# A change to a kernel

A Trainium2 kernel in raw Bass. Each change is traced through the code before it is run; then its result is given, and at the end why.

## The inputs

From the reference program:

~~~python
kernel_name = 'mk_cond_seq_d2_seqx_r2_d5aec8'
~~~

The reference program's inputs, by name, type and shape:

~~~text
x: float32 [2, 2048, 512]
cond_1024: float32 [2, 512]
mask_BxSxSx11_ik0: int32 [2, 2048, 2048, 11]
L0_cond_W_self: float32 [512, 1024]
L0_cond_b_self: float32 [512]
L0_cond_w_bias: float32 [11]
L0_cond_b_bias: float32 []
L0_cond_Wq: float32 [2, 512, 512]
L0_cond_bq: float32 [2, 512]
L0_cond_Wk: float32 [2, 512, 512]
L0_cond_bk: float32 [2, 512]
L0_cond_Wout: float32 [2, 16, 32, 512]
L0_cond_bout: float32 [2, 512]
L1_cond_Wqkv: float32 [512, 1536]
L1_cond_bqkv: float32 [1536]
L1_cond_Wproj: float32 [512, 512]
L1_cond_bproj: float32 [512]
L1_cond_W1: float32 [512, 2048]
L1_cond_b1: float32 [2048]
L1_cond_W2: float32 [2048, 512]
L1_cond_b2: float32 [512]
L1_cond_Wt: float32 [512, 3072]
L1_cond_bt: float32 [3072]
L1_cond_g1: float32 [512]
L1_cond_be1: float32 [512]
L1_cond_g2: float32 [512]
L1_cond_be2: float32 [512]
~~~

## The kernel

This version passes the check below. Parts that the changes do not touch are left out, as marked.

~~~python
import concourse.bass as bass
from concourse import mybir
from contextlib import ExitStack
import numpy as np
F32 = mybir.dt.float32
F32R = mybir.dt.float32r
I32 = mybir.dt.int32
ALU = mybir.AluOpType
ACT = mybir.ActivationFunctionType
AX = mybir.AxisListType
P = 128
B = 2
S = 2048
# ... lines 14 to 26 left out
EPS = 1e-5
# ... lines 28 to 50 left out
def steps(eng, sem, first=0):
    count = [0]
    def link(ins):
        count[0] += 1
        ins.then_inc(sem, 1)
        eng.wait_ge(sem, first + count[0])
    return link
def raw(ap):
    return ap.bitcast(F32)
class Mem:
    def __init__(self, nc, ctx, tag):
        self.nc, self.ctx, self.tag, self.used = nc, ctx, tag, []
    def sb(self, name, shape, dt=F32, side=None):
        return self.ctx.enter_context(self.nc.sbuf_tensor(f"{self.tag}_{name}", shape, dt, side=side))
    def ps(self, name, shape=(P, 512), dt=F32):
        return self.ctx.enter_context(self.nc.psum_tensor(f"{self.tag}_{name}", list(shape), dt))
    def sem(self, name):
        self.used.append(self.nc.alloc_semaphore(f"{self.tag}_{name}"))
        return self.used[-1]
# ... lines 70 to 72 left out
    def retire(self):
        self.nc.clear_and_free_semaphores(self.used)
        self.nc.all_engine_barrier()
    def sems(self, name, n):
        return [self.sem(f"{name}{i}") for i in range(n)]
def setup_phase(nc, io, keep):
    with ExitStack() as ctx:
# ... lines 80 to 114 left out
        ld_t = m.sems("ld_t", 3)
# ... lines 116 to 124 left out
        dv = m.sem("dv")
# ... lines 126 to 209 left out
        def _(pool):
# ... lines 211 to 220 left out
            for b in range(B):
                pool.wait_ge(w1_ready, B)
                nc.gpsimd.tensor_tensor(LW[:, 1, b, :, 0:D], WsT[:, 0:DC, :], LW[:, 0, b, :, 0:D], ALU.subtract).then_inc(w1_ready, 1)
        @block.vector
        def _(dve):
            link = steps(dve, dv)
            dve.wait_ge(ld_small, 16 * 6)
            dve.wait_ge(e_ready, 1)
            link(nc.vector.tensor_scalar_add(e_cond[:], e_cond[:], 1.0))
            link(nc.vector.reciprocal(e_cond[:], e_cond[:]))
            dve.wait_ge(cleared, 4)
            silu_v = pads[:, SILU:SILU + DC, 0:B]
            nc.vector.tensor_tensor(silu_v, cond_v, e_cond[:].rearrange("p (c b) -> p c b", b=B), ALU.mult).then_inc(silu_ready, 1)
# ... lines 234 to 245 left out
            for j in range(DC):
                cq = pads[:, CQ + j * B:CQ + (j + 1) * B, 0].unsqueeze(2).to_broadcast([P, B, NONGT])
                last = nc.vector.tensor_tensor(qnz[:, j], nz[:].rearrange("p (b m) -> p b m", b=B), cq, ALU.mult)
            link(last)
            for j in range(DC):
                last = nc.vector.scalar_tensor_tensor(sf20[:, j, :, 0:NONGT], turned_a[:, j, B:2 * B, 0:NONGT], col("b_self", j),
                                                      qnz[:, j], ALU.add, ALU.add)
# ... lines 253 to 257 left out
            for d in range(2):
                bk = col("bk", d * DC, DC).unsqueeze(2).unsqueeze(3).to_broadcast([P, DC, B, NONGT])
                last = nc.vector.tensor_tensor(kt[:, d].rearrange("p j (b m) -> p j b m", b=B), turned_k[:, d, :, :, 0:NONGT], bk, ALU.add)
            link(last)
            dve.wait_ge(cleared, 8)
            for r in range(HPC):
                dst = Kblk[r * HD:(r + 1) * HD, :, :, :, r * NONGT:(r + 1) * NONGT].rearrange("p d j b m -> p (d j) b m")
                src = kt[r * HD:(r + 1) * HD].rearrange("p d j (b m) -> p (d j) b m", m=NONGT)
                last = nc.vector.tensor_scalar(dst, src, SCALE, None, ALU.mult)
# ... lines 267 to 277 left out
            nc.vector.tensor_tensor(gates[64:64 + B, 0, :], pb[6][64:64 + B, :], gates[64:64 + B, 0, :], ALU.add).then_inc(gate_ready, 1)
            dve.wait_ge(row_hi, 1)
            nc.vector.tensor_tensor(row_parts[0:64, 1, part(0)], rows_a[0:64, :], row_parts[0:64, 0, part(0)], ALU.subtract)
            dve.wait_ge(row_hi, 2)
            nc.vector.tensor_tensor(row_parts[64:P, 1, part(0)], pb[5][64:P, :], row_parts[64:P, 0, part(0)], ALU.subtract).then_inc(parts_ready, 1)
            for n in (1, 2):
                dve.wait_ge(row_hi, n + 2)
                nc.vector.tensor_tensor(row_parts[:, 1, part(n)], pb[n][:, 0:width(n)], row_parts[:, 0, part(n)], ALU.subtract).then_inc(parts_ready, 1)
            dve.wait_ge(mod_done, 2)
            nc.vector.tensor_copy(mod_rows[1][0:96, :], pb[7][0:96, :]).then_inc(mod_read, 1)
            nc.vector.tensor_tensor(gates[64:64 + B, 1, :], pb[7][64:64 + B, :], gates[64:64 + B, 1, :], ALU.add).then_inc(gate_ready, 1)
            def column(n):
# ... lines 290 to 293 left out
                return nc.vector.tensor_scalar(tp[:, n, :], src, cols[:, bt + ch:bt + ch + 1], None, ALU.add)
            def per_chunk(ap):
                return ap.unsqueeze(2).to_broadcast([P, B, S // 512, DC])
            def modulation(k):
# ... lines 298 to 301 left out
                link(nc.vector.tensor_scalar_add(scale1[:, k], scale, 1.0))
                link(nc.vector.tensor_tensor(moda[:, k], scale1[:, k], g, ALU.mult))
                link(nc.vector.tensor_tensor(modb[:, k], scale1[:, k], be, ALU.mult))
                link(nc.vector.tensor_tensor(modb[:, k], modb[:, k], shift, ALU.add))
# ... lines 306 to 308 left out
            for b in range(B):
                for d in range(2):
                    for ic in range(DC):
                        dve.wait_ge(h_hi, n + 1)
                        at = slice(D + d * HM, D + (d + 1) * HM)
                        nc.vector.tensor_tensor(LW[:, 1, b, ic, at], pb[6 + n % 2][:, 0:HM], LW[:, 0, b, ic, at], ALU.subtract).then_inc(h_lo, 1)
# ... lines 315 to 317 left out
                        if n % 8 == 7:
                            link(last)
# ... lines 320 to 414 left out
def graph_phase(nc, io, keep):
    with ExitStack() as ctx:
        m = Mem(nc, ctx, "gat")
        NT = B * S // P
# ... lines 419 to 427 left out
        mf = [m.sb(f"mf{i}", [P, MW]) for i in range(2)]
        mw = [m.sb(f"mw{i}", [P, MW]) for i in range(2)]
        zeros = m.sb("zeros", [P, 1, 1])
        n4 = [m.sb(f"n4{i}", [P, P], F32R) for i in range(2)]
        count = m.sb("count", [P, 2 * NONGT])
        vb = m.sb("vb", [P, 2 * NONGT])
        neg = m.sb("neg", [P, 2 * NONGT])
        open_ = m.sb("open", [P, 2 * NONGT])
        bias = m.sb("bias", [P, 2 * NONGT])
        aff = m.sb("aff", [P, 2, HM])
        prob = m.sb("prob", [P, 2, HM])
        top = m.sb("top", [P, 2 * H])
        total = m.sb("total", [P, 2 * H])
        wT = m.sb("wT", [GM, 2, DC * P])
        p_aff = m.ps("p_aff", [P, 2, 512])
        p_sf = [m.ps(f"p_sf{i}") for i in range(2)]
        p_wT = m.ps("p_wT", [P, 2, 512])
        p_n = m.ps("p_n")
# ... lines 446 to 452 stand in the diff
        sf_done, w_ready, wT_done, wT_ready, att_done, x1_ready, mask_read, dv, terms = [
            m.sem(x) for x in ("sf_done", "w_ready", "wT_done", "wT_ready", "att_done", "x1_ready", "mask_read", "dv", "terms")]
        NPIECE = DC * 3
# ... lines 456 to 462 stand in the diff
            for t in range(NT):
                body(t, t % 2, t // NB, t % NB)
        def piece(n):
            return n // 3, slice(n % 3 * D, (n % 3 + 1) * D)
        @block.sync
        def _(sp):
            def load(t, s, b, tb):
                sp.dma_start(xT[s][:], xT_v[:, :, b, bass.ds(tb * P, P)]).then_inc(loaded[s], 16)
                sp.dma_start(msk[s][:], io["mask"][bass.ds(t * P, P), :]).then_inc(loaded[s], 16)
            def load_row(t):
                if t >= 5:
                    sp.wait_ge(stored[(t - 5) % 2], (t - 5) // 2 * 16 + 16)
                sp.dma_start(xrow[t % 5][:], io["x"][t * P:(t + 1) * P, :]).then_inc(row_loaded[t % 5], 16)
            def store(t, s):
                sp.wait_ge(x1_ready, t + 1)
                sp.dma_start(io["x1_d"][bass.ds(t * P, P), :], xrow[t % 5][:]).then_inc(stored[s], 16)
            for t in range(2):
                load(t, t, 0, t)
# ... lines 481 to 483 left out
            def body(t, s, b, tb):
# ... lines 485 to 487 left out
                    load(t + 2, s, b, tb + 2)
                elif b + 1 < B:
                    load(t + 2, s, b + 1, tb + 2 - NB)
                if at_least(t, 1):
                    store(t - 1, 1 - s)
                    if t + 3 < NT:
                        load_row(t + 3)
                if W_LOAD <= t < W_LOAD + NPIECE:
                    c, at = piece(t - W_LOAD)
                    sp.dma_start(stage[:, c, at], io["Wqkv"][c * P:(c + 1) * P, at]).then_inc(w_loaded[t - W_LOAD], 16)
                if X_LOAD <= t < X_LOAD + 8:
                    k, nt = divmod(t - X_LOAD, 4)
                    if t == X_LOAD:
                        sp.wait_ge(w_lo, NPIECE)
                        for x in stored:
                            sp.wait_ge(x, 16 * 4)
                    src = io["x1_d"][(k * 4 + nt) * P:(k * 4 + nt + 1) * P, :]
                    sp.dma_start(x_rows[k][:, nt, :], src).then_inc(first_x[k], 16)
# ... lines 506 to 512 stand in the diff
            nc.gpsimd.memset(zeros[:], 0.0).then_inc(ones_ready, 1)
            for k in range(2):
                nc.gpsimd.memset(raw(n4[k][:]), 0.0).then_inc(ones_ready, 1)
            pool.wait_ge(ones_ready, 3)
            def mask_terms(t):
                pool.wait_ge(mask_read, t + 1)
                if t >= 1:
                    pool.wait_ge(sub_ready, t)
                nc.gpsimd.tensor_scalar(open_[:], count[:], 0.0, None, ALU.is_gt).then_inc(terms, 1)
                nc.gpsimd.tensor_scalar(neg[:], count[:], 0.0, NEG, ALU.is_le, ALU.mult).then_inc(terms, 1)
                pool.wait_ge(terms, t * 4 + 2)
                nc.gpsimd.tensor_tensor(neg[:], vb[:], neg[:], ALU.add).then_inc(terms, 1)
                pool.wait_ge(terms, t * 4 + 3)
                nc.gpsimd.tensor_scalar(bias[:], neg[:], keep["bb"][:], None, ALU.add).then_inc(terms, 1)
            def body(t, s, b, tb):
                pool.wait_ge(loaded[s], (t - s) * 16 + 32)
                if at_least(t, 2):
                    pool.wait_ge(sf_done, t - 1)
                if at_least(t, 2):
                    pool.wait_ge(mask_read, t - 1)
                nc.gpsimd.tensor_tensor(xs[s][:, 0], xT[s][:], zeros[:].to_broadcast([P, DC, P]), ALU.add).then_inc(x_part, 1)
                nc.gpsimd.tensor_copy(mf[s][:], msk[s][:]).then_inc(mask_part, 1)
                pool.wait_ge(x_part, t + 1)
                nc.gpsimd.tensor_tensor(xs[s][:, 1], xT[s][:], xs[s][:, 0], ALU.subtract).then_inc(x_split, 1)
                if t >= 1:
                    mask_terms(t - 1)
                pool.wait_ge(mask_part, t + 1)
                nc.gpsimd.tensor_tensor(mw[s][:], mf[s][:], keep["wl_bc"][:], ALU.mult).then_inc(mask_ready, 1)
                if W_LOW <= t < W_LOW + NPIECE:
                    c, at = piece(t - W_LOW)
                    pool.wait_ge(w_hi, t - W_LOW + 1)
                    nc.gpsimd.tensor_tensor(W[:, 1, c, at], stage[:, c, at], W[:, 0, c, at], ALU.subtract).then_inc(w_lo, 1)
            per_batch(pool, body)
            mask_terms(NT - 1)
        @block.scalar
        def _(act):
            def row_sum(t):
                act.wait_ge(row_loaded[t % 5], (t // 5 + 1) * 16)
                if t >= 2:
                    act.wait_ge(n_done, t - 1)
                if t >= 1:
                    act.wait_ge(sums_ready, t)
                nc.scalar.activation(unused[:], xrow[t % 5][:], ACT.Identity, accum_out=sums[t % 2][:]).then_inc(sums_ready, 1)
            row_sum(0)
            row_sum(1)
# ... lines 558 to 563 stand in the diff
                nc.scalar.activation(wT[:], p_wT[0:GM], ACT.Identity).then_inc(wT_ready, 1)
                if t + 2 < NT:
                    row_sum(t + 2)
                if W_HIGH <= t < W_HIGH + NPIECE:
                    c, at = piece(t - W_HIGH)
                    act.wait_ge(w_loaded[t - W_HIGH], 16)
                    nc.scalar.activation(W[:, 0, c, at], stage[:, c, at], ACT.Identity).then_inc(w_hi, 1)
            per_batch(act, body)
        @block.vector
        def _(dve):
            NL = 4
            def mask_sums(t, s):
                dve.wait_ge(mask_ready, t + 1)
                if t >= 1:
                    dve.wait_ge(terms, t * 4)
                nc.vector.tensor_reduce(count[:], mf[s][:].rearrange("p (k l) -> p k l", l=L), AX.X, ALU.add)
                nc.vector.tensor_reduce(vb[:], mw[s][:].rearrange("p (k l) -> p k l", l=L), AX.X, ALU.add).then_inc(mask_read, 1)
            def row_flags(t, s):
                dve.wait_ge(n_done, t + 1)
# ... lines 583 to 587 left out
            def rest(t, s):
# ... lines 589 to 591 left out
                nc.vector.scalar_tensor_tensor(xrow[t % 5][:], p_sf[s][:], 0.0, xrow[t % 5][:], ALU.max, ALU.add).then_inc(x1_ready, 1)
            mask_sums(0, 0)
            row_flags(0, 0)
            def body(t, s, b, tb):
                link = steps(dve, dv, t * NL)
# ... lines 597 to 599 left out
                    return ap.rearrange("p (d h) -> p d h", d=2).unsqueeze(3).to_broadcast([P, 2, H, NONGT])
                a4 = aff[:].rearrange("p d (h m) -> p d h m", m=NONGT)
                dve.wait_ge(aff_done, t + 1)
                dve.wait_ge(terms, t * 4 + 4)
                if at_least(t, 1):
                    dve.wait_ge(exp_ready, t)
                nc.vector.tensor_tensor(a4, p_aff[:, :, 0:HM].rearrange("p d (h m) -> p d h m", m=NONGT),
                                        heads(open_[:]), ALU.mult).then_inc(aff_read, 1)
                dve.wait_ge(aff_read, t + 1)
                link(nc.vector.tensor_tensor(a4, a4, heads(bias[:]), ALU.add))
                link(nc.vector.tensor_reduce(top[:], aff[:].rearrange("p d (h m) -> p (d h) m", m=NONGT), AX.X, ALU.max))
                nc.vector.tensor_tensor(a4, a4, of_head(top[:]), ALU.subtract).then_inc(sub_ready, 1)
                if before(t, NT - 1):
                    mask_sums(t + 1, 1 - s)
                    row_flags(t + 1, 1 - s)
                p4 = prob[:].rearrange("p d (h m) -> p d h m", m=NONGT)
                dve.wait_ge(exp_ready, t + 1)
                link(nc.vector.tensor_reduce(total[:], prob[:].rearrange("p d (h m) -> p (d h) m", m=NONGT), AX.X, ALU.add))
                link(nc.vector.reciprocal(total[:], total[:]))
# ... lines 619 to 625 stand in the diff
            pe.wait_ge(ones_ready, 3)
            def row_sums(t, s):
                pe.wait_ge(sums_ready, t + 1)
                if t >= 1:
                    pe.wait_ge(n_ready, t)
                nc.tensor.matmul(p_n[:, 0:P], sums[s][:].to_broadcast([P, P]), ident[:], start=True, stop=True).then_inc(n_done, 1)
            def scores(t, s, b):
                pe.wait_ge(x_split, t + 1)
                if at_least(t, 1):
                    pe.wait_ge(aff_read, t)
                outs = [(p_aff[:, d, 0:HM], slice(D + d * HM, D + (d + 1) * HM)) for d in range(2)]
                for k, w in PASSES:
                    for c in range(DC):
                        for o, at in outs:
                            nc.tensor.matmul(o, xs[s][:, k, c, :], LW[:, w, b, c, at], start=(k + w + c == 0), stop=False)
                pe.wait_ge(n_ready, t + 1)
                for o, at in outs:
                    last = nc.tensor.matmul(o, n4[s][:], r4[:, b, at], start=False, stop=True)
# ... lines 644 to 655 left out
            def body(t, s, b, tb):
# ... lines 657 to 675 left out
                if before(t, NT - 2):
                    row_sums(t + 2, s)
            per_batch(pe, body)
def norm_rows(nc, dve, link, x, stats, mv, rstd, tmp, var_ready, root_ready, n):
    ve, r = tmp[:, 0:4], rstd[:]
    for nt in range(3):
        last = nc.vector.bn_stats(stats[:, nt, :], x[:, nt, :])
    link(last)
    nc.vector.bn_stats(stats[:, 3, :], x[:, 3, :])
    for nt in range(3):
        last = nc.vector.bn_aggr(mv[:, nt, :], stats[:, nt, :])
    link(last)
    nc.vector.tensor_scalar_add(ve[:, 0:3], mv[:, 0:3, 1], EPS)
    link(nc.vector.bn_aggr(mv[:, 3, :], stats[:, 3, :]))
    nc.vector.tensor_scalar_add(ve[:, 3:4], mv[:, 3:4, 1], EPS).then_inc(var_ready, 1)
    dve.wait_ge(root_ready, n + 1)
    link(nc.vector.reciprocal(r, tmp[:, 4:8]))
    link(nc.vector.tensor_tensor(tmp[:, 8:12], r, r, ALU.mult))
    link(nc.vector.tensor_tensor(tmp[:, 8:12], tmp[:, 8:12], ve, ALU.mult))
    link(nc.vector.tensor_scalar(tmp[:, 8:12], tmp[:, 8:12], -0.5, 1.5, ALU.mult, ALU.add))
    link(nc.vector.tensor_tensor(r, r, tmp[:, 8:12], ALU.mult))
NORM_LINKS = 8
def qkv_phase(nc, io, keep):
    with ExitStack() as ctx:
        m = Mem(nc, ctx, "qkv")
        NCH = B * S // 512
        cols, ident, modA, modB = keep["cols"], keep["ident"], keep["modA"], keep["modB"]
        W, xr, xn = keep["q_W"], keep["q_x"], keep["q_xn"]
        bv = m.sb("bv", [P, D])
        rows = keep["VB"][:].rearrange("p b d j n -> p (b d j) n").rearrange("p (k j) n -> p k (j n)", k=4)
        th, vs = [rows[:, 0], rows[:, 1]], [rows[:, 2], rows[:, 3]]
        flat = keep["LW"][:].rearrange("p k b c n -> p (k b c n)")
# ... lines 708 to 715 stand in the diff
        pM = [m.ps(f"pM{i}") for i in range(2)]
        b_loaded = m.sem("b_loaded")
        x_loaded, q_stored, v_stored = m.sems("x_loaded", 2), m.sems("q_stored", 4), m.sems("v_stored", 2)
        var_ready, root_ready, xn_ready, tr_done, h_hi, h_lo = [
            m.sem(x) for x in ("var_ready", "root_ready", "xn_ready", "tr_done", "h_hi", "h_lo")]
        q_done, q_hi, q_lo, v_done, v_ready, dv, stats_done = [
            m.sem(x) for x in ("q_done", "q_hi", "q_lo", "v_done", "v_ready", "dv", "stats_done")]
        aggr_done = m.sem("aggr_done")
        first_q, first_k, first_mx = keep["a_q"], keep["a_k"], keep["a_mx"]
        heads_loaded, m_done, m_read = m.sem("heads_loaded"), m.sem("m_done"), m.sem("m_read")
        top_ready, nm_hi, top_rows, ones_ready = [m.sem(x) for x in ("top_ready", "nm_hi", "top_rows", "ones_ready")]
        block = m.block()
        ORDER = [("q", 0), ("q", 1), ("v", 0), ("q", 2), ("q", 3), ("h", 0), ("v", 1), ("h", 1), ("q", 4), ("h", 2), ("q", 5),
                 ("h", 3), ("v", 2), ("q", 6), ("q", 7), ("v", 3)]
        NM, AHEAD = 64, 24
        USES = [(0, q) for q in range(NM)] + [(1, 0), (1, 1), "turn"] + [(1, q) for q in range(2, AHEAD)]
        TURN = USES.index("turn")
        HEADS = NCH // B
# ... lines 734 to 737 left out
        k_v = io["qk_d"][1].rearrange("a (g h p) n -> a g p h n", h=2, p=HD)[:, 0]
        def maxima_behind(i, e):
            if (i, e) not in SLOTS:
                return range(0)
            at = SLOTS.index((i, e))
            return range(at * len(USES) // len(SLOTS), (at + 1) * len(USES) // len(SLOTS))
        x_v = io["x1_d"].rearrange("(n p) d -> p n d", p=P)
        @block.sync
        def _(sp):
            def load(i, s):
                sp.dma_start(xr[s], x_v[:, bass.ds(i * 4, 4), :]).then_inc(x_loaded[s], 16)
            sp.dma_start(bv[:], io["rows"][5:6, :].to_broadcast([P, D])).then_inc(b_loaded, 16)
            def load_heads(i):
                at = slice(i * 512, (i + 1) * 512)
                for x in (q_stored[0], q_stored[1], q_stored[2], q_stored[3]):
                    sp.wait_ge(x, 16 * 2 * (i + 1))
                for r in range(3):
                    sp.dma_start(raw(first_q[r * HD:(r + 1) * HD, :, at]), q_v[(0, 0, 1)[r], :, :, at]).then_inc(heads_loaded, 16)
# ... lines 756 to 762 stand in the diff
                        load_heads(i - 1)
                    if kind == "q":
                        sp.wait_ge(q_lo, i * 8 + j + 1)
                        dst = io["qk_d"][j // 4, :, (j % 4) * P:(j % 4 + 1) * P, bass.ds(i * 512, 512)]
                        sp.dma_start(dst.rearrange("a p n -> p a n"), raw(qs[j % 4])).then_inc(q_stored[j % 4], 16)
                    elif kind == "v":
                        sp.wait_ge(v_ready, i * 4 + j + 1)
                        sp.dma_start(io["v_d"][bass.ds(i * 512 + j * P, P), :], vs[j % 2]).then_inc(v_stored[j % 2], 16)
                    if TURN in maxima_behind(i, e):
                        sp.wait_ge(m_read, TURN + 1)
                        for w in range(2):
                            for h in range(2):
                                row = first_q[3 * HD + w:3 * HD + w + 1, h, 0:S // 2]
                                sp.dma_start(raw(row).rearrange("a (t n) -> a t n", n=P), raw(nm[h * 8:(h + 1) * 8, w, :])).then_inc(top_rows, 16)
            for i in range(NCH):
                body(i, i % 2)
            for x in q_stored:
                sp.wait_ge(x, 16 * 2 * NCH)
            for x in v_stored:
                sp.wait_ge(x, 16 * 2 * NCH)
            sp.wait_ge(top_rows, 64)
            sp.wait_ge(ones_ready, 1)
        @block.gpsimd
        def _(pool):
            nc.gpsimd.memset(raw(first_k[3 * HD:3 * HD + 2]), 1.0).then_inc(ones_ready, 1)
# ... lines 788 to 794 stand in the diff
                if c >= 2 or at_least(i, 1):
                    act.wait_ge(h_lo, i * 4 + c - 1)
                if c == 0 and at_least(i, 2):
                    act.wait_ge(v_done, i * 4 - 4)
# ... lines 799 to 805 stand in the diff
                for e, (kind, j) in enumerate(ORDER):
                    if e == 2 and before(i, NCH - 1):
                        root(i + 1)
                    if kind == "q":
                        n = i * 8 + j
                        act.wait_ge(q_done, n + 1)
                        if j >= 2 or at_least(i, 1):
                            act.wait_ge(q_lo, n - 1)
                        if j >= 4 or at_least(i, 1):
                            act.wait_ge(q_stored[j % 4], (i * 2 + j // 4) * 16)
                        bias = cols[:, COLS["bqk"][0] + j:COLS["bqk"][0] + j + 1]
                        nc.scalar.activation(tq[j % 2][:], pq[n % 3][:], ACT.Identity, bias=bias)
                        nc.scalar.activation(qs[j % 4][:, 0, :], pq[n % 3][:], ACT.Identity, bias=bias).then_inc(q_hi, 1)
                    elif kind == "h" and before(i, NCH - 1):
                        h_parts(i + 1, 1 - s, j)
            for i in range(NCH):
                body(i, i % 2)
        @block.vector
        def _(dve):
            def row_stats(i, s, rows):
                if at_least(i, 2) and rows[0] == 0:
                    dve.wait_ge(x_loaded[s], (i - s) * 8)
# ... lines 828 to 843 stand in the diff
                link(nc.vector.tensor_scalar(t, t, -0.5, 1.5, ALU.mult, ALU.add))
                link(nc.vector.tensor_tensor(r, r, t, ALU.mult))
            def normal(i, s, rows):
                if at_least(i, 1) and rows[0] == 0:
                    dve.wait_ge(tr_done, i * 4)
                for nt in rows:
                    nc.vector.tensor_scalar(xn[:, nt, :], xr[s][:, nt, :], mv[:, nt, 0:1], rstd[:, nt:nt + 1],
                                            ALU.subtract, ALU.mult).then_inc(xn_ready, 1)
            def norm_behind(e, i, s):
                if e == 0:
                    row_stats(i, s, (0, 1))
                elif e == 1:
                    row_stats(i, s, (2, 3))
                    variances(i)
                elif e == 2:
                    factors(i)
                    normal(i, s, (0, 1))
                elif e == 3:
                    normal(i, s, (2, 3))
            def maximum(at):
                dve.wait_ge(m_done, at + 1)
                if at == TURN:
                    turned = pM[at % 2][0:S // P, 0:P]
                    nc.vector.tensor_copy(nm[:, 0, :], turned).then_inc(nm_hi, 1)
                    dve.wait_ge(nm_hi, 1)
                    nc.vector.tensor_tensor(nm[:, 1, :], turned, nm[:, 0, :], ALU.subtract).then_inc(m_read, 1)
                    return
                half, q = USES[at]
                if (half, q) == (1, 0):
                    dve.wait_ge(top_ready, 1)
                nc.vector.tensor_reduce(first_mx[:, q // 4, q % 4:q % 4 + 1], pM[at % 2][:], AX.X, ALU.max).then_inc(m_read, 1)
                if at == NM - 1:
                    dve.wait_ge(m_read, NM)
                    nc.vector.tensor_reduce(top[:], first_mx[:], AX.X, ALU.max, negate=True).then_inc(top_ready, 1)
# ... lines 878 to 885 stand in the diff
            def body(i, s):
                for e, (kind, j) in enumerate(ORDER):
                    if kind == "q":
                        dve.wait_ge(q_hi, i * 8 + j + 1)
                        nc.vector.tensor_tensor(qs[j % 4][:, 1, :], tq[j % 2][:], qs[j % 4][:, 0, :], ALU.subtract).then_inc(q_lo, 1)
                    elif kind == "h":
                        if before(i, NCH - 1):
                            h_low(i + 1, 1 - s, j)
                    else:
                        dve.wait_ge(v_done, i * 4 + j + 1)
                        if j >= 2 or at_least(i, 1):
                            dve.wait_ge(v_stored[j % 2], (i * 2 + j // 2) * 16)
                        nc.vector.tensor_tensor(vs[j % 2], pv[:], bv[:], ALU.add).then_inc(v_ready, 1)
                    for q in maxima_behind(i, e):
                        maximum(q)
                    if before(i, NCH - 1):
                        norm_behind(e, i + 1, 1 - s)
            for i in range(NCH):
                body(i, i % 2)
# ... lines 905 to 912 stand in the diff
                    last = nc.tensor.transpose(pT[c % 2][:, nt * P:(nt + 1) * P], xn[:, nt, c * P:(c + 1) * P], ident[:])
                last.then_inc(tr_done, 1)
            for c in range(DC):
                transposes(0, c)
            def maximum(at):
                if at == 0:
                    pe.wait_ge(heads_loaded, 6 * HEADS * 16)
                if at >= 2:
                    pe.wait_ge(m_read, at - 1)
                if at == TURN:
                    pe.wait_ge(top_ready, 1)
                    nc.tensor.transpose(pM[at % 2][0:S // P, 0:P], top[:], ident[:]).then_inc(m_done, 1)
                    return
                half, q = USES[at]
                h, t, mc = q // 32, half * 8 + q // 4 % 8, q % 4
                nc.tensor.matmul(pM[at % 2][:], first_q[0:3 * HD, h, t * P:(t + 1) * P], first_k[0:3 * HD, h, mc * 512:(mc + 1) * 512],
                                 start=True, stop=True).then_inc(m_done, 1)
            def body(i, s):
# ... lines 931 to 961 left out
def attention_phase(nc, io, keep):
    with ExitStack() as ctx:
# ... lines 964 to 997 left out
        loaded, v_loaded, o_stored = m.sems("loaded", U), m.sems("v_loaded", 2), m.sem("o_stored")
# ... lines 999 to 1002 left out
        top_rows = m.sems("top_rows", U)
        first_sent, sent = m.sems("first_sent", 2), m.sems("sent", 2)
# ... lines 1005 to 1131 left out
        def _(pool):
# ... lines 1133 to 1140 left out
            def send(n, i, j):
# ... lines 1142 to 1147 left out
                nc.gpsimd.dma_start(gathered[i][:], prob[step % PR][:], accum_op=ALU.add).then_inc(sent[i], 16)
            def split(n):
# ... lines 1150 to 1154 left out
                nc.gpsimd.tensor_tensor(inv[:, 1, :], rec[:], inv[:, 0, :], ALU.subtract).then_inc(inverted, 1)
            for g in range(NG):
                for half in range(2):
                    n = g * 2 + half
                    for i in range(1, NA + 1):
# ... lines 1160 to 1171 left out
                        nc.gpsimd.tensor_tensor(acc[half][:], old[:], new[:], ALU.add).then_inc(added, 1)
# ... lines 1173 to 1237 left out
        def _(dve):
# ... lines 1239 to 1248 left out
            def parts(n):
# ... lines 1250 to 1256 left out
                nc.vector.tensor_tensor(nm[:, 1, :], turned, nm[:, 0, :], ALU.subtract).then_inc(m_read, 1)
            def invert(n):
# ... lines 1259 to 1261 left out
                nc.vector.reciprocal(rec[:], packed[:]).then_inc(rec_ready, 1)
# ... lines 1263 to 1351 left out
def proj_phase(nc, io, keep):
    with ExitStack() as ctx:
        m = Mem(nc, ctx, "prj")
        NCH = B * S // 512
# ... lines 1356 to 1369 left out
        of = [keep["p_of"], m.sb("of1", [P, DC, 512])]
        ht = [m.sb(f"ht{i}", [P, 512]) for i in range(4)]
        stats, mv = m.sb("stats", [P, 4, 6]), m.sb("mv", [P, 4, 2])
        rstd, tmp, shift = m.sb("rstd", [P, 4]), m.sb("tmp", [P, 8]), m.sb("shift", [P, 4])
# ... lines 1374 to 1379 left out
        o_loaded, z_loaded, x_loaded = m.sems("o_loaded", 2), m.sems("z_loaded", 2), m.sems("x_loaded", 2)
        ones_ready, bias_split, b_stored = m.sem("ones_ready"), m.sem("bias_split"), m.sem("b_stored")
        x_stored, h_stored = m.sems("x_stored", 2), m.sems("h_stored", 4)
        var_ready, root_ready, xn_ready, tr_done, h_ready, o_hi, o_lo = [
            m.sem(x) for x in ("var_ready", "root_ready", "xn_ready", "tr_done", "h_ready", "o_hi", "o_lo")]
        p_done, x2_ready, stats_done, dv, o_scaled, rows_ready, bias_ready = [
            m.sem(x) for x in ("p_done", "x2_ready", "stats_done", "dv", "o_scaled", "rows_ready", "bias_ready")]
# ... lines 1387 to 1429 left out
        def _(act):
# ... lines 1431 to 1446 left out
            def root(i):
                act.wait_ge(var_ready, i + 1)
                nc.scalar.activation(tmp[:, 4:8], tmp[:, 0:4], ACT.Sqrt).then_inc(root_ready, 1)
            def normal(i, s):
# ... lines 1451 to 1453 left out
                for nt in range(4):
                    nc.scalar.activation(xn[:, nt, :], x2[s][:, nt, :], ACT.Identity, bias=shift[:, nt:nt + 1],
                                         scale=rstd[:, nt:nt + 1]).then_inc(xn_ready, 1)
# ... lines 1457 to 1464 left out
            root(0)
            normal(0, 0)
            for i in range(NCH):
# ... lines 1468 to 1481 left out
                if i + 1 < NCH:
                    root(i + 1)
# ... lines 1484 to 1487 left out
        def _(pool):
            def low(i, s, c):
                pool.wait_ge(o_hi, i * DC + c + 1)
                nc.gpsimd.tensor_tensor(os_[s][:, 1, c, :], of[s][:, c, :], os_[s][:, 0, c, :], ALU.subtract).then_inc(o_lo, 1)
# ... lines 1492 to 1498 left out
            def body(i, s):
# ... lines 1500 to 1502 left out
                if i == 0:
                    pool.wait_ge(w_lo, DC)
                    nc.gpsimd.tensor_tensor(scaled[:], stage[:], gate[1][:].unsqueeze(1).to_broadcast([P, DC, D]), ALU.mult).then_inc(late_scaled, 1)
                if i == 2:
                    pool.wait_ge(late_hi, 1)
                    nc.gpsimd.tensor_tensor(W[1][:, 1], scaled[:], W[1][:, 0], ALU.subtract).then_inc(late_w, 1)
# ... lines 1509 to 1511 left out
        def _(dve):
            def scale(i, s, c, factor):
# ... lines 1514 to 1516 left out
                nc.vector.tensor_tensor(of[s][:, c, :], of[s][:, c, :], factor[:], ALU.mult).then_inc(o_scaled, 1)
            for c in range(DC):
                scale(0, 0, c, pp[c])
            for c in range(DC):
                nc.vector.tensor_tensor(scaled[:, c, :], stage[:, c, :], gate[0][:], ALU.mult).then_inc(w_scaled, 1)
            for c in range(DC):
                dve.wait_ge(w_hi, c + 1)
                nc.vector.tensor_tensor(W[0][:, 1, c, :], scaled[:, c, :], W[0][:, 0, c, :], ALU.subtract).then_inc(w_lo, 1)
            for b in range(B):
                nc.vector.tensor_tensor(bias_row[:, b, :], bp[0:1, :], gate[b][0:1, :], ALU.mult).then_inc(bias_ready, 1)
# ... lines 1527 to 1529 left out
            for b in range(B):
                dve.wait_ge(bias_ready, B + b + 1)
                nc.vector.tensor_tensor(bias_lo[:, b, :], bias_row[:, b, :], bias_hi[:, b, :], ALU.subtract).then_inc(bias_split, 1)
            def body(i, s):
                link = steps(dve, dv, i * 6)
                for nt in range(4):
# ... lines 1536 to 1542 left out
                    nc.vector.tensor_tensor(row, pp[nt][:], xr[s][:, nt, :], ALU.add).then_inc(x2_ready, 1)
# ... lines 1544 to 1546 left out
                    nc.vector.bn_stats(stats[:, nt, :], row).then_inc(stats_done, 1)
                    dve.wait_ge(stats_done, n + 1)
                    last = nc.vector.bn_aggr(mv[:, nt, :], stats[:, nt, :])
                link(last)
                ve, r, rp, t = tmp[:, 0:4], rstd[:], pr[:, 0:4], pr[:, 4:8]
                nc.vector.tensor_scalar_add(ve, mv[:, :, 1], EPS).then_inc(var_ready, 1)
                dve.wait_ge(root_ready, i + 1)
                if at_least(i, 1):
                    dve.wait_ge(xn_ready, i * 4)
                nc.vector.reciprocal(r, tmp[:, 4:8])
                link(nc.vector.reciprocal(rp, tmp[:, 4:8]))
                link(nc.vector.tensor_tensor(t, rp, r, ALU.mult))
                link(nc.vector.tensor_tensor(t, t, ve, ALU.mult))
                link(nc.vector.tensor_scalar(t, t, -0.5, 1.5, ALU.mult, ALU.add))
                link(nc.vector.tensor_tensor(rp, t, r, ALU.mult))
                nc.vector.tensor_copy(r, rp)
                nc.vector.scalar_tensor_tensor(shift[:], rp, -1.0, mv[:, :, 0], ALU.mult, ALU.mult).then_inc(rows_ready, 1)
# ... lines 1564 to 1566 left out
        def _(pe):
# ... lines 1568 to 1596 left out
            def turn(i, c):
                if c == 0:
                    pe.wait_ge(xn_ready, i * 4 + 4)
# ... lines 1600 to 1630 left out
def mlp_phase(nc, io, keep):
    with ExitStack() as ctx:
        m = Mem(nc, ctx, "mlp")
        NCH = B * S // 512
# ... lines 1635 to 1647 left out
        w_loaded, w_hi, w_lo = m.sems("w_loaded", 2), m.sem("w_hi"), m.sem("w_lo")
        h_loaded, x_loaded, g_loaded, stored = m.sems("h_loaded", 2), m.sems("x_loaded", 2), m.sems("g_loaded", 2), m.sems("stored", 4)
# ... lines 1650 to 1663 left out
        def _(sp):
# ... lines 1665 to 1685 left out
            def body(i, s):
# ... lines 1687 to 1692 left out
                for nt in range(4):
                    sp.wait_ge(y_ready, i * 4 + nt + 1)
                    sp.dma_start(io["out"][bass.ds(i * 512 + nt * P, P), :], y[nt][:]).then_inc(stored[nt], 16)
# ... lines 1696 to 1698 left out
            for x in stored:
# ... lines 1700 to 1737 left out
        def _(pool):
            def body(i, s):
                for c in range(DC):
                    pool.wait_ge(h_hi, i * 4 + c + 1)
                    nc.gpsimd.tensor_tensor(hs[s][:, 1, c, :], hf[c % 2][:], hs[s][:, 0, c, :], ALU.subtract).then_inc(h_lo, 1)
            tiles(pool, NCH, 2, body)
        @block.vector
        def _(dve):
            def split_low(n):
                dve.wait_ge(w_hi, n + 1)
                nc.vector.tensor_tensor(piece(n)(1), xr[n % 2][:], piece(n)(0), ALU.subtract).then_inc(w_lo, 1)
            split_low(0)
            split_low(1)
            def low(n, j):
                dve.wait_ge(u_hi, n + 1)
                nc.vector.tensor_tensor(us[j % 2][:, 1, :], tu[j % 2][:], us[j % 2][:, 0, :], ALU.subtract).then_inc(u_lo, 1)
            def outputs(i, s):
                dve.wait_ge(x_loaded[s], (i - s) * 8 + 16)
                dve.wait_ge(g_loaded[s], (i - s) * 8 + 16)
                for nt in range(4):
                    dve.wait_ge(a_done, i * 4 + nt + 1)
                    if at_least(i, 1):
                        dve.wait_ge(stored[nt], i * 16)
                    nc.vector.tensor_tensor(y[nt][:], pa[nt][:], b2[:], ALU.add).then_inc(a_read, 1)
                for nt in range(4):
                    dve.wait_ge(a_read, i * 4 + nt + 1)
                    nc.vector.tensor_tensor(y[nt][:], y[nt][:], gate[s][:], ALU.mult).then_inc(gated, 1)
                for nt in range(4):
                    dve.wait_ge(gated, i * 4 + nt + 1)
                    nc.vector.tensor_tensor(y[nt][:], y[nt][:], xr[s][:, nt, :], ALU.add).then_inc(y_ready, 1)
# ... lines 1768 to 1813 left out
def build(nc, io, upto=9):
    for name, shape, dt in [("x1_d", (B * S, D), F32), ("gate_d", (2, B * S // 512, D), F32),
                            ("qk_d", (2, 2, D, B * S), F32), ("v_d", (B * S, D), F32),
                            ("o_d", (D, B * S), F32), ("z_d", (2, H, B * S), F32), ("x2_d", (B * S, D), F32), ("h2_d", (D, B * S), F32)]:
        io[name] = nc.dram_tensor(name, shape, dt, kind="Internal").ap()
    with ExitStack() as ctx:
        m = Mem(nc, ctx, "keep")
        keep = {"cols": m.sb("cols", [P, NCOLS]), "ident": m.sb("ident", [P, P]),
                "modA": m.sb("modA", [P, 2, B * S // 512 * DC]), "modB": m.sb("modB", [P, 2, B * S // 512 * DC])}
        with ExitStack() as early:
            e = Mem(nc, early, "graph")
            keep["floor4"] = e.sb("floor4", [4, 1])
            keep["wl_bc"] = e.sb("wl_bc", [P, 2 * NONGT * L])
            keep["bb"] = e.sb("bb", [P, 1])
            keep["LW"] = e.sb("LW", [P, 2, B, DC, D + 2 * HM], F32R)
            keep["VB"] = e.sb("VB", [P, B, 2, DC, P])
            keep["r4"] = e.sb("r4", [P, B, D + 2 * HM], F32R)
            setup_phase(nc, io, keep)
            keep["q_W"] = e.sb("W", [P, 2, DC, 3 * D], F32R)
# ... lines 1833 to 1838 stand in the diff
            keep["a_q"], keep["a_k"] = [h.sb(x, [P, 2, S], F32R, side="right") for x in ("q", "k")]
            keep["a_mx"] = h.sb("mx", [P, S // P, 4], side="right")
            if upto > 1:
                qkv_phase(nc, io, keep)
        with ExitStack() as early:
            e = Mem(nc, early, "proj_early")
            keep["p_stage"] = e.sb("stage", [P, DC, D])
            keep["p_bp"] = e.sb("bp", [P, D])
            keep["p_gate"] = [e.sb(f"gate{b}", [P, D]) for b in range(B)]
            keep["p_of"] = e.sb("of", [P, DC, 512])
            keep["p_z_heads"] = e.sb("z_heads", [P, 2, 512], F32R)
            keep["p_zt"], keep["p_heads_r"] = keep["p_z_heads"][:, 0, :], keep["p_z_heads"][:, 1, :]
            keep["p_heads"] = e.sb("heads", [P, D])
            if upto > 2:
                attention_phase(nc, io, keep)
            heads.close()
            if upto > 3:
                proj_phase(nc, io, keep)
            if upto > 4:
# ... lines 1858 to 1895 left out
~~~

## The check

Each version is built for the chip and then run in the instruction-level simulator with its race detector on. The run must end, and the outputs must be finite and agree with the reference within bounds. A version can fail by a data race, a semaphore race, a deadlock, NaN or inf, wrong values, a read of memory that it has not written, or a refusal by the build. The simulator fills memory that was never written with NaN and refuses most reads of bytes that still belong to an earlier tile.

## Change 1, to the kernel above

~~~diff
--- before.py
+++ after.py
@@ -446,7 +446,9 @@
         ones_ready = m.sem("ones_ready")
         loaded = m.sems("loaded", 2)
         row_loaded, sums_ready = m.sems("row_loaded", 5), m.sem("sums_ready")
-        stored = m.sems("stored", 2)
+        stored = keep["x1_stored"]
+        var_ready, root_ready = m.sem("var_ready"), m.sem("root_ready")
+        stats, mv, rstd, tmp = keep["q_stats"], keep["q_mv"], keep["q_rstd"], keep["q_tmp"]
         x_split, x_part, mask_ready, mask_part = [m.sem(x) for x in ("x_split", "x_part", "mask_ready", "mask_part")]
         n_done, n_ready, aff_done, aff_read, sub_ready, exp_ready = [
             m.sem(x) for x in ("n_done", "n_ready", "aff_done", "aff_read", "sub_ready", "exp_ready")]
@@ -456,7 +458,8 @@
         w_loaded, w_hi, w_lo = m.sems("w_loaded", NPIECE), m.sem("w_hi"), m.sem("w_lo")
         stage, W, x_rows = keep["q_stage"], keep["q_W"], keep["q_x"]
         first_x = m.sems("first_x", 2)
-        W_LOAD, W_HIGH, W_LOW, X_LOAD = 3, 6, 8, 22
+        W_LOAD, W_HIGH, W_LOW, X_LOAD, FIRST_ROWS = 3, 6, 8, 21, 26
+        rows_seen = m.sem("rows_seen")
         block = m.block()
         xT_v = io["xT"].rearrange("b (c p) n -> p c b n", p=P)
         def per_batch(eng, body):
@@ -506,7 +509,6 @@
             per_batch(sp, body)
             store(NT - 1, 1)
             for s in range(2):
-                sp.wait_ge(stored[s], 16 * NT // 2)
                 sp.wait_ge(first_x[s], 16 * 4)
         @block.gpsimd
         def _(pool):
@@ -558,6 +560,9 @@
             def body(t, s, b, tb):
                 act.wait_ge(sub_ready, t + 1)
                 nc.scalar.activation(prob[:], aff[:], ACT.Exp).then_inc(exp_ready, 1)
+                if t == NT - 1:
+                    act.wait_ge(var_ready, 1)
+                    nc.scalar.activation(tmp[:, 4:8], tmp[:, 0:4], ACT.Sqrt).then_inc(root_ready, 1)
                 act.wait_ge(wT_done, t + 1)
                 if at_least(t, 1):
                     act.wait_ge(att_done, t)
@@ -619,7 +624,30 @@
                 nc.vector.tensor_tensor(p4, p4, of_head(total[:]), ALU.mult).then_inc(w_ready, 1)
                 if at_least(t, 1):
                     rest(t - 1, 1 - s)
+                if FIRST_ROWS <= t < FIRST_ROWS + 4:
+                    nt = t - FIRST_ROWS
+                    if nt == 0:
+                        dve.wait_ge(first_x[0], 16 * 4)
+                    nc.vector.bn_stats(stats[:, nt, :], x_rows[0][:, nt, :]).then_inc(rows_seen, 1)
+                if t == FIRST_ROWS + 4:
+                    dve.wait_ge(rows_seen, 4)
+                    for nt in range(4):
+                        last = nc.vector.bn_aggr(mv[:, nt, :], stats[:, nt, :])
+                    last.then_inc(rows_seen, 1)
+                    dve.wait_ge(rows_seen, 5)
+                    nc.vector.tensor_scalar_add(tmp[:, 0:4], mv[:, :, 1], EPS).then_inc(var_ready, 1)
             per_batch(dve, body)
+            dve.wait_ge(root_ready, 1)
+            r, f = rstd[:], tmp[:, 8:12]
+            link = steps(dve, rows_seen, 5)
+            link(nc.vector.reciprocal(r, tmp[:, 4:8]))
+            link(nc.vector.tensor_tensor(f, r, r, ALU.mult))
+            link(nc.vector.tensor_tensor(f, f, tmp[:, 0:4], ALU.mult))
+            link(nc.vector.tensor_scalar(f, f, -0.5, 1.5, ALU.mult, ALU.add))
+            link(nc.vector.tensor_tensor(r, r, f, ALU.mult))
+            for nt in range(4):
+                nc.vector.tensor_scalar(keep["q_xn"][:, nt, :], x_rows[0][:, nt, :], mv[:, nt, 0:1], rstd[:, nt:nt + 1],
+                                        ALU.subtract, ALU.mult)
             rest(NT - 1, 1)
         @block.tensor
         def _(pe):
@@ -708,8 +736,9 @@
         hs = [flat[:, i * 4096:(i + 1) * 4096].rearrange("p (k c n) -> p k c n", k=2, c=DC) for i in range(2)]
         tq = [m.sb(f"tq{i}", [P, 512]) for i in range(2)]
         qs = [flat[:, 8192 + i * 1024:8192 + (i + 1) * 1024].rearrange("p (k n) -> p k n", k=2) for i in range(4)]
-        stats, mv = m.sb("stats", [P, 4, 6]), m.sb("mv", [P, 4, 2])
-        rstd, tmp = m.sb("rstd", [P, 4]), m.sb("tmp", [P, 12])
+        stats, mv, rstd, tmp = keep["q_stats"], keep["q_mv"], keep["q_rstd"], keep["q_tmp"]
+        x1_stored = keep["x1_stored"]
+        m.used += x1_stored
         pT = [m.ps(f"pT{i}") for i in range(2)]
         pq = [m.ps(f"pq{i}") for i in range(3)]
         pv = m.ps("pv")
@@ -756,7 +785,11 @@
                     sp.dma_start(raw(first_k[r * HD:(r + 1) * HD, :, at]), k_v[(0, 1, 0)[r], :, :, at]).then_inc(heads_loaded, 16)
             def body(i, s):
                 if before(i, NCH - 2):
-                    sp.wait_ge(xn_ready, i * 4 + 4)
+                    if i >= 1:
+                        sp.wait_ge(xn_ready, i * 4)
+                    if i + 2 == NCH - 1:
+                        for x in x1_stored:
+                            sp.wait_ge(x, 16 * NCH * 2)
                     load(i + 2, s)
                 for e, (kind, j) in enumerate(ORDER):
                     if e == 3 and 1 <= i <= HEADS:
@@ -788,7 +821,7 @@
         @block.scalar
         def _(act):
             def root(i):
-                act.wait_ge(var_ready, i + 1)
+                act.wait_ge(var_ready, i)
                 nc.scalar.activation(tmp[:, 4:8], tmp[:, 0:4], ACT.Sqrt).then_inc(root_ready, 1)
             def h_parts(i, s, c):
                 act.wait_ge(tr_done, i * 4 + c + 1)
@@ -799,7 +832,6 @@
                 a, b = modA[:, 0, bass.ds(i * DC + c, 1)], modB[:, 0, bass.ds(i * DC + c, 1)]
                 nc.scalar.activation(th[c % 2], pT[c % 2][:], ACT.Identity, bias=b, scale=a)
                 nc.scalar.activation(hs[s][:, 0, c, :], pT[c % 2][:], ACT.Identity, bias=b, scale=a).then_inc(h_hi, 1)
-            root(0)
             for c in range(DC):
                 h_parts(0, 0, c)
             def body(i, s):
@@ -828,16 +860,16 @@
                 for nt in rows:
                     nc.vector.bn_stats(stats[:, nt, :], xr[s][:, nt, :]).then_inc(stats_done, 1)
             def variances(i):
-                dve.wait_ge(stats_done, i * 4 + 4)
+                dve.wait_ge(stats_done, i * 4)
                 for nt in range(4):
                     last = nc.vector.bn_aggr(mv[:, nt, :], stats[:, nt, :])
                 last.then_inc(aggr_done, 1)
-                dve.wait_ge(aggr_done, i + 1)
+                dve.wait_ge(aggr_done, i)
                 nc.vector.tensor_scalar_add(tmp[:, 0:4], mv[:, :, 1], EPS).then_inc(var_ready, 1)
             def factors(i):
-                link = steps(dve, dv, i * 5)
+                link = steps(dve, dv, (i - 1) * 5)
                 r, t = rstd[:], tmp[:, 8:12]
-                dve.wait_ge(root_ready, i + 1)
+                dve.wait_ge(root_ready, i)
                 link(nc.vector.reciprocal(r, tmp[:, 4:8]))
                 link(nc.vector.tensor_tensor(t, r, r, ALU.mult))
                 link(nc.vector.tensor_tensor(t, t, tmp[:, 0:4], ALU.mult))
@@ -878,8 +910,6 @@
             def h_low(i, s, c):
                 dve.wait_ge(h_hi, i * 4 + c + 1)
                 nc.vector.tensor_tensor(hs[s][:, 1, c, :], th[c % 2], hs[s][:, 0, c, :], ALU.subtract).then_inc(h_lo, 1)
-            for e in range(4):
-                norm_behind(e, 0, 0)
             for c in range(DC):
                 h_low(0, 0, c)
             dve.wait_ge(b_loaded, 16)
@@ -905,8 +935,8 @@
         @block.tensor
         def _(pe):
             def transposes(i, c):
-                if c == 0:
-                    pe.wait_ge(xn_ready, i * 4 + 4)
+                if c == 0 and i >= 1:
+                    pe.wait_ge(xn_ready, i * 4)
                 if c >= 2 or at_least(i, 1):
                     pe.wait_ge(h_hi, i * 4 + c - 1)
                 for nt in range(4):
@@ -1833,6 +1863,9 @@
             keep["q_stage"] = e.sb("stage", [P, DC, 3 * D])
             rows = keep["q_stage"][:].rearrange("p c n -> p (c n)").rearrange("p (k n d) -> p k n d", k=3, d=D)
             keep["q_x"], keep["q_xn"] = [rows[:, 0], rows[:, 1]], rows[:, 2]
+            keep["q_stats"], keep["q_mv"] = e.sb("stats", [P, 4, 6]), e.sb("mv", [P, 4, 2])
+            keep["q_rstd"], keep["q_tmp"] = e.sb("rstd", [P, 4]), e.sb("tmp", [P, 12])
+            keep["x1_stored"] = [nc.alloc_semaphore(f"x1_stored{i}") for i in range(2)]
             graph_phase(nc, io, keep)
             heads = ExitStack()
             h = Mem(nc, heads, "heads")
~~~

### Trace

1. Hunks in order.
 - Graph semaphores: `stored` becomes `keep["x1_stored"]`; new `var_ready`, `root_ready`, and views of kept `stats, mv, rstd, tmp`.
 - Constants: X_LOAD goes from 22 to 21, FIRST_ROWS = 26, new `rows_seen`.
 - SP end of graph: the wait `stored[s] >= 16*NT//2` is removed.
 - ACT, t = NT-1: Sqrt on `tmp`.
 - DVE: bn_stats at t = 26..29, bn_aggr at t = 30, then the Newton steps and `q_xn` after the loop.
 - qkv: takes the kept buffers, and `m.used += x1_stored`.
 - qkv SP: changed waits before `load(i + 2, s)`.
 - qkv ACT, DVE and PE: counts shift down by one chunk; the chunk 0 normalisation is removed.
 - build: allocates four small buffers and two semaphores.

2. Sizes: NT = 32 from `io["x1_d"]` tiles of 128 rows, NB = 16, DC = 4 (from `flat` slices of 4096 = 2·4·512), NCH = 8. The kept buffers need 96 + 32 + 16 + 48 bytes per partition, a small growth. They move out of the qkv phase and are open before both users. The graph total cannot be formed.

3. X_LOAD = 21: is `stage` free when x1 rows land in it? `W_LOW <= t < W_LOW + NPIECE` gives pool pieces at t = 8..19, and `sp.wait_ge(w_lo, NPIECE)` waits for all 12. Each w_lo piece waits for its w_hi, so the ACT reads are covered too. Rows 0..7 must be in DRAM: the wait is 64 on each `stored`, the first four even and four odd stores. Load_row waits keep the stores of one parity one at a time in this range, so 64 cannot be reached by mixed increments. This holds.

4. DVE statistics. First_x[0] is fed by SP at t = 21..24 and reaches 64; SP body 24 needs x1_ready 24, from DVE body 24, earlier than t = 26. No cycle shows. Rows_seen is 4 after t = 29, 5 after the aggregate at t = 30, then `steps(dve, rows_seen, 5)` waits for 6, 7, 8, 9, 10. All are DVE increments, so the counts are exact.

5. ACT at t = 31 issues Exp, then waits var_ready 1, which DVE raised in body 30. DVE body 31 needs exp_ready 32, issued before that wait. Root_ready 1 then releases DVE after its loop. No deadlock.

6. `q_xn` is `rows[2]`, the last third of `stage`. The DVE write follows the first_x wait, hence w_lo 12. In qkv, `transposes(0, c)` has no wait for xn. The write is an engine instruction of the previous block, and `retire` holds `nc.all_engine_barrier()` between the phases. The block's own exit is not printed; other kept engine results cross phases in the same way, such as the W pieces.

7. qkv counts at chunk i = 1: stats_done 4 after row_stats of chunk 1, wanted 4; aggr_done 1, wanted 1; var_ready 1, ACT wants 1; root_ready 1, wanted 1; steps start at 0. Xn_ready reaches 4, and PE wants 4. Chunk 7: stats 28, aggr 7, steps from 30, xn 28. All agree. `normal(1)` wants tr_done 4, given by transposes of chunk 0.

8. `load(i + 2, s)` overwrites xr[s] of chunk i. For i = 0 the readers were DVE instructions of the graph phase, before the barrier. For i >= 1, xn_ready i·4 is the completion of `normal(i)`. Closed.

9. The removed `stored` waits: which x1_d stores are known to be complete when qkv reads them? Store(t-1) goes out in body t. `load_row(t + 3)` waits `stored[(t - 5) % 2]` for the row index it loads, and only while t + 3 < 32, so the last is load_row(31) in body 28. It waits stored[0] >= 13·16 + 16 = 224, the even stores 0..26. Load_row(30), in body 27, waits stored[1] >= 12·16 + 16 = 208, the odd stores 1..25. Tiles 27 to 31 are therefore not covered by any printed wait on `stored` in the graph phase.

10. qkv SP: load(2) at i = 0 reads tiles 8..11, which are covered. Load(5) at i = 3 reads 20..23, covered. Load(6) at i = 4 reads `x_v[:, 24:28, :]`, tiles 24..27. The guard `if i + 2 == NCH - 1` is true only at i = 5, so at i = 4 the only added wait is xn_ready 16. Tile 27's store raised stored[1] to 224, and nobody has waited for that value. Load(7) at i = 5 does wait for 256 = 16·16 on both and is covered.

11. Could something else order store 27 before load 6? Both go out on the SP queue, and store 27 is followed there by load_row(31) and the last first_x[1] load of body 28, which are waited for. The Trainium skill's DMA page says two DMAs through the same engine are not ordered, and that completion is not FIFO per issuing engine; the first DMA's full semaphore count orders a dependent read. So those later completions may not cover tile 27. The barrier orders engines, and an asynchronous store is not an engine instruction. Lines 485 to 487 (the waits before the input load) and the block helper are left out and may not be guessed at.

12. A second exposure of the same removal: stores 28..31 read `xrow` slots while the graph tensors are freed, and qkv then writes `bv`, `tq` and the right-side heads. The `xrow` address is in left-out lines, so an overlap cannot be decided.

13. Semaphore clearing: x1_stored is not in the graph's `m.used`, so it survives that retire. qkv clears it after the wait for 256, when no increment remains. No fault there.

14. Weighing: counts, deadlocks and first writes close. Likely: The open place is the DRAM read of x1_d tile 27 by load(6), one tile short of what the guard covers. The forecast is a data race between that store and that load; it would disappear only if the detector treated DMAs of one queue as ordered or if an unseen line waited.

Verdict before the run: it fails with a data race (chance of passing: 37 in 100).

### Result

The version failed with a data race.

~~~text
RaceCondition: Single-core race (core 0)
WRITE(heads_k) without proper synchronization with prior op READ(gat_xrow0) that updates x1_stored0 to 256, but this WRITE only waited on x1_stored0 >= 224 since its last clear or decrement (96 increments before that are not counted). The prior op is SDMA packets on HWDGE queue of SP (qSPDynamicHW) engines 0,1,2,3,4,5,6,7,8,9,10,11,12,13,14,15 (#195 on engine 0).
Prior Instruction I-945 :  SP DMACopy wait:S[gat_x1_ready]>=31 out=[dt.float32@x1_d_set+1966080:[[512, 128], [1, 512]]] in=[dt.float32@gat_xrow0_set:[[512, 128], [1, 512]]] queue=qSPDynamicHW mode=Copy oob_is_err=True cce_op=AluOpType.bypass single_packet=False ant_dge_precooked=True  update:S[x1_stored0]+=16
Current Instruction I-5092 :  PL Memset out=[dt.float32@heads_k_set+393216:[[4096, 2], [1, 4096]]] mode=Const constant=1065353216  update:S[qkv_ones_ready]++1
~~~

## Trying a fix

Step 12 found it, leaving the overlap open: store 30 (offset 1966080 = 30·65536) reads `gat_xrow0` until `x1_stored0` is 256, while Pool's `heads_k` memset has only 224 behind it. Here SP, Pool and ACT are made to wait before they first write freed bytes; SP's early wait also comes before step 10's load.

~~~diff
--- before.py
+++ after.py
@@ -776,4 +776,6 @@
             def load(i, s):
                 sp.dma_start(xr[s], x_v[:, bass.ds(i * 4, 4), :]).then_inc(x_loaded[s], 16)
+            for x in x1_stored:
+                sp.wait_ge(x, 16 * NCH * 2)
             sp.dma_start(bv[:], io["rows"][5:6, :].to_broadcast([P, D])).then_inc(b_loaded, 16)
             def load_heads(i):
@@ -788,7 +790,4 @@
                     if i >= 1:
                         sp.wait_ge(xn_ready, i * 4)
-                    if i + 2 == NCH - 1:
-                        for x in x1_stored:
-                            sp.wait_ge(x, 16 * NCH * 2)
                     load(i + 2, s)
                 for e, (kind, j) in enumerate(ORDER):
@@ -818,4 +817,6 @@
         @block.gpsimd
         def _(pool):
+            for x in x1_stored:
+                pool.wait_ge(x, 16 * NCH * 2)
             nc.gpsimd.memset(raw(first_k[3 * HD:3 * HD + 2]), 1.0).then_inc(ones_ready, 1)
         @block.scalar
@@ -835,4 +836,6 @@
             for c in range(DC):
                 h_parts(0, 0, c)
+            for x in x1_stored:
+                act.wait_ge(x, 16 * NCH * 2)
             def body(i, s):
                 for e, (kind, j) in enumerate(ORDER):
~~~

Both semaphores reach 16·16 = 256 from stores already issued, so the waits cannot deadlock. They precede the Pool memset, every SP load of qkv and ACT's first `tq` write. DVE's maxima follow `heads_loaded` through PE, so they are ordered too. The clear in `retire` still follows full counts. The remaining risk is a second fault hidden so far, such as the unsignalled `q_xn` writes at the phase border or a left-out line writing freed bytes. Chance of passing: 85 in 100.

The patched version passed the check.

The run confirms that the missing completion wait was the fault. The patch cures it, though it was not run on a chip. No run tested a hunk alone: the Pool waits answer the message, and the earlier SP waits come before step 10's load. The ACT waits guard `tq`, whose overlap with an `xrow` slot rests on left-out lines, so they may be more order than needed. The patch gives up some overlap of the last stores with qkv; the early normalisation stays.

## Why change 1 failed

The rule comes from the Trainium skill's DMA page: a DMA's full completion count shows that it has finished, its read of the source included, and a smaller count does not. Before the change, `sp.wait_ge(stored[s], 16 * NT // 2)` at the end of the graph phase, followed by the barrier in `retire`, protected the freed bytes. On a chip the store could therefore write ones into x1_d; not run.

The trace in hindsight. The forecast of a data race was right, but the pair it ranked first is not the one reported. Step 9 decided it: the deleted wait, and 224 and 208 as the last counts awaited. Step 12 named the real pair's kind, "qkv then writes `bv`, `tq` and the right-side heads", and stopped because the `xrow` address is in left-out lines; the message settles the overlap for one slot.

Step 14 is wrong in "The open place is the DRAM read of x1_d tile 27 by load(6)": the open place is the Pool memset, the one reported. The load(6) pair was never run alone; in the patched version SP's waits ahead of the `bv` load come before it. On step 6: the W pieces raise `w_hi` and `w_lo`, and SP waits for `w_lo`, while the `q_xn` writes raise no semaphore.

To carry over. When a phase-end wait on outgoing DMAs is deleted, check both sides of each DMA: later readers and writers of the destination, and every later write, by an engine or a DMA, that may reuse the freed source buffer.
